# A change to a kernel

A Trainium2 kernel in raw Bass. Each change is traced through the code before it is run; then its result is given, and at the end why.

## The inputs

The reference program's inputs, by name, type and shape:

~~~text
x: float32 [6250, 512]
src: int32 [100000]
dst: int32 [100000]
L0_gnn_W1: float32 [512, 256]
L0_gnn_b1: float32 [256]
L0_gnn_W2: float32 [256, 512]
L0_gnn_b2: float32 [512]
L0_mix_kqv_w: float32 [512, 1536]
L0_mix_kqv_b: float32 [1536]
L0_mix_proj_w: float32 [512, 512]
L0_mix_proj_b: float32 [512]
L0_mix_n1_g: float32 [512]
L0_mix_n1_b: float32 [512]
L0_mix_n2_g: float32 [512]
L0_mix_n2_b: float32 [512]
L0_mix_mlp_w1: float32 [512, 512]
L0_mix_mlp_b1: float32 [512]
L0_mix_mlp_w2: float32 [512, 512]
L0_mix_mlp_b2: float32 [512]
L0_mix_w: float32 [256, 512]
L0_ffn_fc1_w: float32 [256, 512]
L0_ffn_fc1_b: float32 [256]
L0_ffn_fc2_w: float32 [256, 256]
L0_ffn_fc2_b: float32 [256]
~~~

## The kernel

This version passes the check below. Parts that the changes do not touch are left out, as marked.

~~~python
from contextlib import ExitStack
import numpy as np
import concourse.bass as bass
from concourse import mybir
F32, F32R, F16, I32, U16 = mybir.dt.float32, mybir.dt.float32r, mybir.dt.float16, mybir.dt.int32, mybir.dt.uint16
ALU, ACT = mybir.AluOpType, mybir.ActivationFunctionType
N, D, E = 6250, 512, 100000
P, NT = 125, 50
STEPS = NT // 2
HID, M, HL = 256, 256, 256
KC, KH = D // 128, HID // 128
RW = HID + 1
EDGE_ROWS, EDGE_COLS = P, E // P
COLS = 1024
PAIRS = E // 256 + NT
BP = 4
BATCHES = PAIRS // BP
RING = 3 * BP
# ... lines 19 to 25 stand in the diff
SORT = [(level, bit) for level in range(1, 18) for bit in reversed(range(level))]
def sort_ops(i):
    return sum((4 if bit == level - 1 and level < 17 else 2) + turned(k) for k, (level, bit) in enumerate(SORT[:i]))
# ... lines 29 to 35 stand in the diff
        end = at + 1
        while end < len(SORT) and end - at < per_step and not turned(end):
            end += 1
# ... lines 39 to 45 stand in the diff
    turn, second, between = 8, [10] * STEPS, 8
    start, third, lag = turn + sum(second) + between, [], 1
# ... lines 48 to 59 left out
class Step:
    def __init__(self, phase, u):
# ... lines 62 to 68 stand in the diff
def build_program(nc, d):
    ctx = ExitStack()
    with ctx:
        def sb(name, words, dt=F32):
            return ctx.enter_context(nc.sbuf_tensor("sb_" + name, [128, words], dt))
        def new_sem(name):
            return ctx.enter_context(nc.semaphore("s_" + name))
        events, counters = {}, []
        def sem(name):
            counters.append(new_sem(name))
            return counters[-1]
        def ev(name):
            if name not in events:
                events[name] = new_sem("ev_" + name)
# ... lines 83 to 96 stand in the diff
        sb("others", STEP_WORDS + CONST_WORDS - 2 * XT_WORDS)
        LATE = WEIGHTS[:, 0:LATE_WORDS]
        EDGE = WEIGHTS[:, LATE_WORDS:LATE_WORDS + EDGE_WORDS]
        ATT = WEIGHTS[:, LATE_WORDS + EDGE_WORDS:]
        def carver(region):
            at = [0]
            def take(*shape, dt=F32):
                n = int(np.prod(shape))
                words = n if dt in (F32, I32) else (n + 1) // 2
                v = region[:, at[0]:at[0] + words]
                at[0] += (words + 7) // 8 * 8
                assert at[0] <= region.shape[1] + 7, (at[0], region.shape)
                if dt is not F32:
                    v = v.bitcast(dt)
                    if dt is F16:
                        v = v[:, 0:n]
                if len(shape) == 2:
                    v = v.rearrange("p (a b) -> p a b", b=shape[1])
                elif len(shape) == 3:
                    v = v.rearrange("p (a b c) -> p a b c", b=shape[1], c=shape[2])
                return v
# ... lines 118 to 124 stand in the diff
        raw_a = carver(ATT)
        k_raw, kt_raw, folded_k = raw_a(KC, D), raw_a(KC, D), raw_a(KC, M)
        at_start = carver(ACC)
        at_start(6000)
        gnn1_raw = at_start(KC, HID)
        src_i, dst_i, src_row = at_start(EDGE_COLS, dt=I32), at_start(EDGE_COLS, dt=I32), at_start(EDGE_COLS)
        lane_row, src_key = at_start(EDGE_COLS), at_start(EDGE_COLS, dt=I32)
        at_turn = carver(ATT[:, 0:ATT_WORDS // 2])
        dst_f, src_f, pick = at_turn(COLS), at_turn(COLS), at_turn(4, PAIRS)
        key_bits = at_turn(COLS, dt=I32)
# ... lines 135 to 142 stand in the diff
        edge = carver(EDGE)
        keys = [edge(COLS), edge(COLS)]
        last_bits, last_tile, within = edge(4, dt=I32), edge(4), edge(4, NT)
        in_edge = carver(EDGE)
        iota_g, past = in_edge(PAIRS), in_edge(PAIRS, dt=F16)
# ... lines 148 to 151 left out
        ident = const(128)
        pmat = const(KH, D)
        b1_bc, bv_bc, bvp_bc, mb2_bc, b2_bc, fb2_bc = (
            const(HID), const(D), const(D), const(D), const(D), const(HL))
        bk_bc, bkw_bc, bq_bc, bqw_bc = pmat[:, 0], pmat[:, 1, 0:M], mb2_bc, b2_bc[:, 0:M]
        gram_k, gram_q, half_k, half_q = (pmat[:, 1, M + 8 * i:M + 8 * i + 4] for i in range(4))
# ... lines 158 to 160 left out
        n1g, n1b, n2g, n2b = const(KC), const(KC), const(KC), const(KC)
        kqb, m1b, f1b, mean_w = const(2 * KC), const(KC), const(2), const(128)
        iota_p = const(P)
        pair_off = const(PAIRS, dt=I32)
        sum_x, nmean, ssq = const(NT), const(NT), const(NT)
        s1, s12, sinv12, nm12, tmp_a, tmp_b = (const(NT) for _ in range(6))
# ... lines 167 to 169 left out
        after_tile, end_g, part4 = const(1), const(1), const(4)
        ks_bc = const(M)
        zero_row = const(M)
        mvs, tiny, quiet, pool_tiny = const(2, 2), const(1), const(2), const(2)
        s1_ = carver(STEP)
        s1_(2, KC, 2 * P)
        xt = s1_(2, KC, 2 * P)
        xh, xl = (v[:, :].rearrange("p (s c r) -> p s c r", s=2, c=KC) for v in (XH, XL))
        x_in = s1_(2, 2, D)
# ... lines 179 to 187 stand in the diff
        s3_ = carver(STEP)
        x3, y3, h3, gT3 = s3_(2, 2, D), s3_(2, 2, D), s3_(2, D), s3_(KC, 2 * P)
# ... lines 190 to 196 left out
        bank = [ctx.enter_context(nc.psum_tensor(f"bank{i}", [128, 512], F32)) for i in range(6)]
        BA, BB, BC, BD, BE, BF = bank
        turn_bank = ctx.enter_context(nc.psum_tensor("turn_bank", [128, COLS], F32))
        BG, BH = turn_bank[:, 0:512], turn_bank[:, 512:1024]
# ... lines 201 to 203 left out
        table = nc.dram_tensor("hidden_rows", [N, RW], F32).ap()
        y_d = nc.dram_tensor("y_rows", [N, D], F32).ap()
        z_d = nc.dram_tensor("z_rows", [N, D], F32).ap()
        chunks = lambda t: t.rearrange("(c p) n -> p c n", p=128)
        kqv = chunks(d["L0_mix_kqv_w"])
        col = lambda t: t.rearrange("(c p) -> p c", p=128)
        all_engines = sem("phase_end")
# ... lines 211 to 226 stand in the diff
            "h_rows", "h_transposed", "hT", "features", "features_copied", "r_read", "r_rows", "kp_added",
            "hk_products", "q_scaled", "q_transposed", "qT", "y_products", "y_read", "z_sums", "z_rows",
            "mlp2_products", "one_hots", "group_products", "groups_added", "x_high"))
        a_tr, a_t, a_mm = sem("acc_transposed"), sem("accT"), sem("w2_products")
        y_ok = pair("y_rows")
        with_b2, x1_ok, var_ok, rs_ok, llr, ll_tr, ll_t, f1, gl, f2, dl, xu, o_ok = (sem(n) for n in (
            "z_with_b2", "x1_rows", "x1_variances", "x1_inverse_roots", "ll_rows", "ll_transposed", "llT", "fc1",
            "gelu", "fc2", "delta", "x1_scaled", "out_rows"))
        def phase_end(eng, n):
            eng.drain().then_inc(all_engines, 1)
            eng.wait_ge(all_engines, 4 * n + 1)
        ev_fc = sem("fc_in")
        dve_self, pool_self = sem("dve_self"), sem("pool_self")
        dve_own = [sem(f"dve_own{i}") for i in range(4)]
# ... lines 241 to 262 stand in the diff
            table_v = rows(table)
# ... lines 264 to 275 stand in the diff
                sp.wait_ge(w_mm, t.g * 2 + 3)
                load_xt(passes[t.n + 2])
# ... lines 278 to 283 stand in the diff
            for t in each_step(2):
                if t.u + 2 < STEPS:
                    sp.wait_ge(v_mm, t.u + 2)
                    load_xt(passes[t.n + 2])
                store_y(t)
            sp.wait_ge(v_mm, STEPS + 1)
# ... lines 290 to 331 left out
            for t, s in ((mb2_bc, "L0_mix_mlp_b2"), (b2_bc, "L0_gnn_b2")):
                sp.dma_start(t[:, :], d[s].partition_broadcast(128)).then_inc(rows_in, 16)
            sp.dma_start(interp, chunks(d["c_interp"])).then_inc(ev_fc, 16)
            sp.dma_start(fc1_t, chunks(d["fc1_t"])).then_inc(ev_fc, 16)
            for v in range(LAST):
                late_io(v)
            for k in range(3):
# ... lines 339 to 355 stand in the diff
                inst.then_inc(pool_self, 1)
                pool.wait_ge(pool_self, pool_n[0] + 1)
            pool.memset(neg_half[:, :], -0.5)
            pool_seq(pool.memset(pos_half[:, :], 0.5))
            def row_scales(t):
                cols = slice(t.u * 2, t.u * 2 + 2)
                pool.wait_ge(st_sq, t.u + 2)
                pool.tensor_scalar(var4[0:P, 0], ssq[0:P, cols], 1.0 / D, EPS1, ALU.mult, ALU.add)
                pool_seq(pool.tensor_scalar(var4[0:P, 1], ssq[0:P, cols], (1.0 + EPS2) / D, EPS1 * EPS2, ALU.mult, ALU.add))
                pool.tensor_tensor(s1[0:P, cols], var4[0:P, 0], neg_half[0:P, :], ALU.pow)
# ... lines 366 to 394 stand in the diff
            def roots(t):
                pool.wait_ge(var_ok, t.u + 2)
                pool.tensor_tensor(rs[0:P, t.s], ve[0:P, t.s], neg_half[0:P, :], ALU.pow).then_inc(rs_ok, 1)
            for v in range(LAST):
                gathers(TURN + sum(SECOND) + BETWEEN + sum(THIRD[:v]) + RING)
                if 0 <= v - LAG + 1 < STEPS:
                    roots(each_step(0)[v - LAG + 1])
        @block.tensor
# ... lines 403 to 409 stand in the diff
                return mm
            def bias_row(row, raw):
# ... lines 412 to 419 stand in the diff
                    for k in range(KC):
                        pe.matmul(cols[:, c:c + 1], raw[:, k, c * 128:(c + 1) * 128], n1b[:, k:k + 1],
                                  start=k == 0, stop=k == KC - 1)
                for c in range(KC):
                    for k in range(KC):
                        mm = pe.matmul(folds[c // 2][:, (c % 2) * M:(c % 2 + 1) * M], raw_t[:, k, c * 128:(c + 1) * 128],
                                       wt[:, k, :], start=k == 0, stop=k == KC - 1)
                mm.then_inc(ev(name + "_raw"), 1)
            def means(name, raw, folded, bias, wt, banks):
                pe.wait_ge(ev(name + "_gained"), 1)
                mean(banks[0], raw, D)
                mean(banks[1], folded, M)
                for k in range(KC):
                    mm = pe.matmul(banks[2][:, 0:M], bias[:, k, :], wt[:, k, :], start=k == 0, stop=k == KC - 1)
                mm.then_inc(ev(name + "_mean"), 1)
            def next_step(t):
                return Step(t.phase, t.u + 1)
            def product(bk, t, m, parts, off, n):
                rhs = lambda h, c: parts[:, h, c, off:off + n].bitcast(F32R)
                for c in range(KC):
                    high, low = (v[:, t.b, c, m * P:(m + 1) * P].bitcast(F32R) for v in (xh, xl))
                    pe.matmul(bk, high, rhs(0, c), start=c == 0, stop=False)
# ... lines 442 to 483 stand in the diff
                    mm = pe.transpose(turn_bank[:, b * 128:(b + 1) * 128], keys[i % 2][:, b * 128:(b + 1) * 128], ident[:, :])
                mm.then_inc(sort_tr, 1)
            def turn_for(part):
                if part < len(SORT_PARTS) and turned(SORT_PARTS[part][0]):
                    turn_keys(SORT_PARTS[part][0])
            def sort_part(u):
# ... lines 490 to 494 left out
                elif u == SORTED + 2:
                    pe.wait_ge(ev("past"), 1)
                    pe.matmul(BH[:, 0:PAIRS], ones_h[0:NT, :], past[0:NT, :], start=True, stop=True).then_inc(ev("pe_tiles"), 1)
# ... lines 498 to 505 left out
            def phase1(t, last):
                k_products(t, 1)
                turn_for(2 * t.u)
# ... lines 509 to 514 stand in the diff
                    for m in (0, 1):
                        mm = pe.matmul((BC, BD)[k // 2][:, (k % 2) * M:(k % 2 + 1) * M],
# ... lines 517 to 523 stand in the diff
            for bk in (BC, BD):
                mm = pe.matmul(bk[:, :], zero_row[0:1, 0:128], zero_row[0:1, :].unsqueeze(1).to_broadcast([1, 2, M]), start=False, stop=True)
            mm.then_inc(ev("pe_hk"), 1)
            pe.wait_ge(kadd, STEPS + 1)
            pe.wait_ge(w_ok, STEPS * 2 + 1)
# ... lines 529 to 531 left out
            def q_products(t, m):
                if m == 0:
                    pe.wait_ge(split, t.n + 2)
                    pe.wait_ge(w_ok, t.g * 2 + 1)
                pe.wait_ge(sq, t.g * 2 + 1)
                product((BA, BG)[m][0:P, :], t, m, w2_parts, WQ, D).then_inc(k_mm, 1)
                product(BB[0:P, m * M:(m + 1) * M], t, m, w2_parts, WQW, M).then_inc(w_mm, 1)
            group_at = [0]
            def groups(count):
                for n in range(group_at[0], group_at[0] + count):
                    if n % BP == 0:
                        pe.wait_ge(hits, n // BP + 2)
                    pe.wait_ge(gathered[n % RING], 32 * (n // RING + 1))
                    if n >= 2:
# ... lines 546 to 552 stand in the diff
                banks, some = (BC, BD), SECOND[t.u] // 5
# ... lines 554 to 562 left out
                mm.then_inc(v_mm, 1)
# ... lines 564 to 587 left out
            for c in range(KC):
                bk = (BC, BD)[c // 2][:, (c % 2) * M:(c % 2 + 1) * M]
# ... lines 590 to 627 left out
            def features(t, i):
                bk = (BA, BB)[i]
# ... lines 630 to 721 left out
        def _(act):
            act.wait_ge(ev("counters_set"), 1)
            act.wait_ge(ev("consts"), 1)
            def stats(t):
                act.wait_ge(x_ld[t.b], t.loads * 16 + 17)
                act.wait_ge(st_sq, t.u + 1)
                for i in (0, 1):
                    act.activation(stat_junk[0:P, i], x_in[0:P, t.b, i], ACT.Copy,
                                   accum_out=sum_x[0:P, bass.ds(t.u * 2 + i, 1)]).then_inc(st_sum, 1)
                act.wait_ge(st_sum, t.u * 2 + 3)
                act.activation(nmean[0:P, bass.ds(t.u * 2, 2)], sum_x[0:P, bass.ds(t.u * 2, 2)], ACT.Copy,
                               scale=-1.0 / D).then_inc(st_mean, 1)
                act.wait_ge(st_mean, t.u + 2)
                for i in (0, 1):
                    mm = act.activation(stat_junk[0:P, i], x_in[0:P, t.b, i], ACT.Square, bias=nmean[0:P, bass.ds(t.u * 2 + i, 1)],
                                        accum_out=ssq[0:P, bass.ds(t.u * 2 + i, 1)])
                mm.then_inc(st_sq, 1)
            def copy_hT(t, dst):
                for i, bk in ((0, BF), (1, BG)):
                    act.wait_ge(tr, t.g * 2 + i + 2)
                    act.copy(dst[:, t.s, 2 * i:2 * i + 2, :].rearrange("p a b -> p (a b)"), bk[:, 0:500]).then_inc(h_t, 1)
            def exps(t, banks, used):
                for m in (0, 1):
                    act.wait_ge(k_mm, t.g * 2 + m + 2)
                    act.activation(kk[0:P, m], banks[m][0:P, :], ACT.Square, scale=s12[0:P, t.u * 2 + m:t.u * 2 + m + 1],
                                   accum_out=hsq[0:P, m:m + 1]).then_inc(sq, 1)
                act.wait_ge(sq, t.g * 2 + 3)
                act.activation(nxd[0:P, :], hsq[0:P, :], ACT.Copy, scale=-0.5).then_inc(nx, 1)
                act.wait_ge(nx, t.g + 2)
                used(t)
                for m in (0, 1):
                    act.wait_ge(w_ok, t.g * 2 + m + 2)
                    act.activation(kp[0:P, m], kw[0:P, m], ACT.Exp, bias=nxd[0:P, m:m + 1]).then_inc(ex, 1)
            def next_step(t):
                return Step(t.phase, t.u + 1)
            def high_parts(t, used, value):
# ... lines 758 to 782 stand in the diff
                        mm = act.copy(w2_parts[:, 0, :, off:off + n].bitcast(F32R), raw)
                    mm.then_inc(ev("qv_high"), 1)
            def phase2(t, last):
                exps(t, (BA, BG), lambda t: act.wait_ge(qn, t.u + 1))
                act.wait_ge(qt, t.u + 2)
                act.wait_ge(y_mm, t.u + 1)
                act.copy(qpT.rearrange("p a b -> p (a b)"), BF[:, 0:500]).then_inc(qtc, 1)
# ... lines 790 to 807 left out
            def copy_accT(t):
                act.wait_ge(a_tr, t.u + 2)
                act.wait_ge(a_mm, t.u + 1)
                act.copy(accT.rearrange("p a b -> p (a b)"), BF[:, 0:500]).then_inc(a_t, 1)
            def copy_llT(t):
                act.wait_ge(ll_tr, t.u + 2)
                act.wait_ge(f1, t.u + 1)
                act.copy(llT.rearrange("p a b -> p (a b)"), BC[:, 0:2 * P]).then_inc(ll_t, 1)
# ... lines 816 to 831 left out
            for v in range(LAST):
# ... lines 833 to 847 left out
                if a == 2:
                    act.wait_ge(ev("pe_fc1"), 1)
                    act.activation(fc1e.rearrange("p a b -> p (a b)"), BC[:, :], ACT.Copy, scale=0.5).then_inc(ev("a_fc1"), 1)
# ... lines 851 to 853 left out
        def _(dve):
            dve.wait_ge(ev("counters_set"), 1)
            n_self = [0]
            def seq(inst):
                n_self[0] += 1
                inst.then_inc(dve_self, 1)
                dve.wait_ge(dve_self, n_self[0] + 1)
# ... lines 861 to 902 left out
            def sort_stage(i):
# ... lines 904 to 906 left out
                dve.wait_ge(sort_ok, sort_n[0] + 1)
                a_at, b_at, target = keys[i % 2], keys[i % 2], keys[(i + 1) % 2]
                if turned(i):
# ... lines 910 to 912 left out
                    dve.wait_ge(sort_ok, sort_n[0] + 1)
# ... lines 914 to 923 left out
            def sort_stages(first, last):
                for i in range(first, last):
                    sort_stage(i)
# ... lines 927 to 929 left out
            def split_parts(raw, parts, off, n):
                high, low = (parts[:, h, :, off:off + n] for h in (0, 1))
                seq(dve.tensor_copy(high.bitcast(F32R), raw))
                seq(dve.tensor_tensor(low.bitcast(F32R), raw, high, ALU.subtract))
            def centre(raw, bk, n):
                seq(dve.tensor_tensor(raw, raw, bk[:, 0:n].unsqueeze(1).to_broadcast([128, KC, n]), ALU.subtract))
            def gain(raw):
                for k in range(KC):
                    mm = dve.tensor_scalar(raw[:, k, :], raw[:, k, :], n1g[:, k:k + 1], None, ALU.mult)
                return mm
            def low_parts(t):
                dve.wait_ge(x_high, t.n + 2)
                dve.tensor_tensor(xl[:, t.b].bitcast(F32R), xt[:, t.b], xh[:, t.b], ALU.subtract).then_inc(split, 1)
            def gains(name, raw, folded, bias, row, kq_cols, cols, row_bank, folds):
                dve.wait_ge(ev(name + "_raw"), 1)
                dve.tensor_tensor(row[:, :], row[:, :], row_bank[:, :], ALU.add)
                seq(dve.tensor_tensor(kq_cols, kq_cols, cols[:, 0:KC], ALU.add))
                for k in range(KC):
                    dve.tensor_copy(bias[:, k, :], kq_cols[:, k:k + 1].to_broadcast([128, 128]))
                for c in range(KC):
                    dve.tensor_scalar(folded[:, c, :], folds[c // 2][:, (c % 2) * M:(c % 2 + 1) * M],
                                      n1g[:, c:c + 1], None, ALU.mult)
                seq(gain(raw))
                dve.drain().then_inc(ev(name + "_gained"), 1)
            def centre_with_bias(name, raw, folded, row, w_row, gram, half, unused, banks):
                dve.wait_ge(ev(name + "_mean"), 1)
                centre(raw, banks[0], D)
                for k in range(KC):
                    mm = dve.scalar_tensor_tensor(out=unused[:, k], in0=raw[:, k, :], scalar=1.0, in1=row[:, :],
                                                  op0=ALU.mult, op1=ALU.mult, accum_out=gram[:, k:k + 1])
                seq(mm)
                seq(dve.scalar_tensor_tensor(out=unused[:, 0], in0=row[:, :], scalar=-0.5, in1=row[:, :],
                                             op0=ALU.mult, op1=ALU.mult, accum_out=half[:, 0:1]))
                dve.tensor_scalar(w_row[:, :], banks[2][:, 0:M], half[:, 0:1], None, ALU.add)
                for k in range(KC):
# ... lines 965 to 1016 stand in the diff
                def start(self, t):
                    self.t, self.n = t, 0
                def __call__(self, inst):
                    self.n += 1
                    inst.then_inc(self.sem, 1)
                def wait(self):
                    dve.wait_ge(self.sem, self.t.u * self.per + self.n + 1)
            def next_step(t):
                return Step(t.phase, t.u + 1)
            def split_x(t, used, value, own):
                dve.wait_ge(xt_ld[t.b], t.loads * 16 + 17)
                dve.wait_ge(used, value + 1)
                own(dve.tensor_copy(xh[:, t.b].bitcast(F32R), xt[:, t.b]))
                own.wait()
                dve.tensor_tensor(xl[:, t.b].bitcast(F32R), xt[:, t.b], xh[:, t.b], ALU.subtract).then_inc(split, 1)
            def kqw_rows(t, m, bk, row, ready):
                dve.wait_ge(w_mm, t.g * 2 + ready + 1)
                dve.wait_ge(ex, t.g * 2 + 1)
                dve.scalar_tensor_tensor(out=kw[0:P, m], in0=bk, scalar=s12[0:P, t.u * 2 + m:t.u * 2 + m + 1],
                                         in1=row[0:P, :], op0=ALU.mult, op1=ALU.add).then_inc(w_ok, 1)
            own1 = Chain(dve_own[0], 1)
            class Once:
                def __call__(self, inst):
# ... lines 1040 to 1046 stand in the diff
                    last_keys = sorted_keys.bitcast(I32).rearrange("p (q c) -> p q c", c=256)[:, :, 255]
                    ts(last_bits, last_keys, SRC_BITS + 7, ALU.logical_shift_right)
# ... lines 1049 to 1056 left out
                elif u == SORTED + 1:
                    dve.wait_ge(ev("pe_ends"), 1)
                    seq(dve.tensor_tensor(end_g[0:NT, :], BG[0:NT, 0:1], after_tile[0:NT, :], ALU.add))
                    dve.wait_ge(iota_in, 16)
                    dve.tensor_scalar(past[0:NT, :], iota_g[0:NT, :], end_g[0:NT, 0:1], None, ALU.is_ge).then_inc(ev("past"), 1)
                elif u == SORTED + 2:
# ... lines 1063 to 1069 left out
                    dve.drain().then_inc(ev("picks"), 1)
# ... lines 1071 to 1075 left out
                elif u == SORTED + 4:
                    dve.wait_ge(ev("pe_lanes"), 1)
                    for h, bk in ((0, BG), (1, BH)):
                        mm = dve.tensor_tensor(lane_of[:, :, h], bk[:, 0:PAIRS], tile_at, ALU.add)
                    seq(mm)
                    dve.drain().then_inc(ev("rows_listed"), 1)
# ... lines 1082 to 1095 stand in the diff
                dve.tensor_tensor(kps[0:P], kps[0:P], kp[0:P], ALU.add).then_inc(kadd, 1)
                sort_part(2 * t.u + 1)
# ... lines 1098 to 1105 left out
            def add_groups(count):
                for n in range(added[0], added[0] + count):
# ... lines 1108 to 1115 left out
                    dst = ACC[0:P, bass.ds(offs[n], RW)]
                    dve.tensor_tensor(dst, dst, (BE, BH)[n % 2][0:P, 0:RW], ALU.add).then_inc(g_add, 1)
# ... lines 1118 to 1120 left out
            dve.wait_ge(w_mm, STEPS * 2 + 1)
# ... lines 1122 to 1128 left out
            dve.drain().then_inc(ev("hk"), 1)
# ... lines 1130 to 1135 left out
            dve.drain().then_inc(ev("qv_split"), 1)
# ... lines 1137 to 1154 left out
            dve.drain().then_inc(ev("kptv"), 1)
# ... lines 1156 to 1159 left out
            dve.drain().then_inc(ev("pmat"), 1)
# ... lines 1161 to 1307 left out
def shape_constants():
    k = np.arange(128)
    c = {
        "after_tile": (k + 1).astype(np.float32)[:, None],
        "part4": (4 * k[:, None] + np.arange(4)).astype(np.float32),
        "iota_g": np.tile(np.arange(PAIRS, dtype=np.float32), (128, 1)),
        "iota_p": np.tile(np.arange(P, dtype=np.float32), (128, 1)),
# ... lines 1315 to 1342 left out
~~~

## The check

Each version is built for the chip and then run in the instruction-level simulator with its race detector on. The run must end, and the outputs must be finite and agree with the reference within bounds. A version can fail by a data race, a semaphore race, a deadlock, NaN or inf, wrong values, a read of memory that it has not written, or a refusal by the build. The simulator fills memory that was never written with NaN and refuses most reads of bytes that still belong to an earlier tile.

## Change 1, to the kernel above

~~~diff
--- before.py
+++ after.py
@@ -19,7 +19,7 @@
 DST_BITS, SRC_BITS = 13, 13
 KEY_BASE, BLANK_TILE = 1024, 60
 ROUND = 12582912.0
-WK, WKW = 0, D
+WK, WR, WKW = 0, D, D + HID
 WQ, WV, WQW = 0, D, 2 * D
 EPS1, EPS2, EPS_ATTN = 1e-5, 1e-3, 1e-8
 assert PAIRS % BP == 0 and EDGE_ROWS * EDGE_COLS == E
@@ -29,7 +29,7 @@
 def turned(i):
     level, bit = SORT[i]
     return level >= 10 and bit in (level - 1, 6)
-PRESORT = 26
+PRESORT = 15
 def sort_schedule(per_step):
     at, chunks = PRESORT, []
     while at < len(SORT):
@@ -39,7 +39,7 @@
         chunks.append((at, end))
         at = end
     return chunks
-SORT_PARTS = sort_schedule(4)
+SORT_PARTS = sort_schedule(5)
 SORTED = (len(SORT_PARTS) + 1) // 2
 assert SORTED <= STEPS - 6
 def pair_counts():
@@ -62,7 +62,7 @@
         self.phase, self.u = phase, u
         self.j, self.s = u // 2, u % 2
         self.g = u + STEPS * max(0, phase - 1)
-        self.n = u + STEPS * phase
+        self.n = self.g
         self.b, self.loads = self.n % 2, self.n // 2
 def each_step(phase):
     return [Step(phase, u) for u in range(STEPS)]
@@ -83,14 +83,12 @@
             return events[name]
         ACC = sb("acc", NT * RW)
         STEP_WORDS, CONST_WORDS = 12736, 6600
-        W1K_WORDS, WR_WORDS = 2 * KC * (D + M), 2 * KC * HID + 8
-        EDGE_WORDS, LATE_WORDS, ATT_WORDS = 2560, W1K_WORDS + WR_WORDS, 2 * KC * (2 * D + M)
+        EDGE_WORDS, LATE_WORDS, ATT_WORDS = 2560, 2 * KC * (D + HID + M), 2 * KC * (2 * D + M)
         with ExitStack() as shared:
             WEIGHTS, STEP, CONST = (shared.enter_context(nc.sbuf_tensor("sb_" + name, [128, words], F32)) for name, words in (
                 ("weights", LATE_WORDS + EDGE_WORDS + ATT_WORDS), ("step", STEP_WORDS), ("const", CONST_WORDS)))
         XT_WORDS = 2 * KC * 2 * P
-        W1_PARTS = sb("w1_parts", W1K_WORDS)
-        WR_PARTS = sb("wr_parts", WR_WORDS)
+        W1_PARTS = sb("w1_parts", LATE_WORDS)
         sb("edge_part", EDGE_WORDS)
         W2_PARTS = sb("w2_parts", ATT_WORDS)
         XH, XL = sb("x_high", XT_WORDS), sb("x_low", XT_WORDS)
@@ -118,7 +116,6 @@
             return take
         acc = ACC[:, :].rearrange("p (t f) -> p t f", f=RW)
         w1_parts = W1_PARTS[:, :].rearrange("p (h c n) -> p h c n", h=2, c=KC)
-        wr_parts = WR_PARTS[:, 0:2 * KC * HID].rearrange("p (h c n) -> p h c n", h=2, c=KC)
         w2_parts = W2_PARTS[:, :].rearrange("p (h c n) -> p h c n", h=2, c=KC)
         w2_raw = ATT[:, ATT_WORDS // 2:].rearrange("p (c n) -> p c n", c=KC)
         q_raw, v_raw, folded_q = w2_raw[:, :, WQ:WQ + D], w2_raw[:, :, WV:WV + D], w2_raw[:, :, WQW:WQW + M]
@@ -135,8 +132,7 @@
         tile_at = key_bits[:, 0:PAIRS].bitcast(F32)
         in_groups = carver(LATE)
         hit = [in_groups(2 * BP, P), in_groups(2 * BP, P)]
-        last_slots, first_slots = in_groups(2 * RING - 8, RW), carver(LATE[:, W1K_WORDS:])(8, RW)
-        slot = lambda n, h: (first_slots[:, n % RING * 2 + h] if n % RING < 4 else last_slots[:, n % RING * 2 + h - 8])
+        ring = in_groups(2 * RING, RW)
         late = carver(ATT)
         mlp1_w, mlp2_w = late(KC, D), late(KC, D)
         gnn2_w, fc1e, fc2_w, hT3 = late(KH, D), late(2, HL), late(2, HL), late(2, KC, 2 * P)
@@ -179,9 +175,10 @@
         y_out = x_in
         kk, kw, kp, kpn, kps = s1_(2, D), s1_(2, M), s1_(2, M), s1_(2, M), s1_(2, M)
         hsq, nxd, den, rden = s1_(2), s1_(2), s1_(2), s1_(2)
-        qpT, stat_junk, proj_w = s1_(KH, 2 * P), s1_(2, D), s1_(KC, D)
-        rt, junk, qt_raw = kp, kps, proj_w
+        rt, stat_junk, proj_w = s1_(2, HID), s1_(2, D), s1_(KC, D)
+        junk, qt_raw = kps, proj_w
         words = lambda v: v.rearrange("p a b -> p (a b)")
+        qpT = words(rt)[:, 0:KH * 2 * P].rearrange("p (c r) -> p c r", c=KH)
         wt = words(kk).rearrange("p (c n) -> p c n", c=KC)
         vb4, vb_k, vb_q = (words(v).rearrange("p (c n) -> p c n", c=KC) for v in (kw, kpn, kps))
         hk, kptv = x_in[:, 0].rearrange("p a (b c) -> p (a b) c", c=M), x_in[:, 1].rearrange("p a (b c) -> p (a b) c", c=M)
@@ -211,16 +208,16 @@
         pair = lambda name: [sem(name + "0"), sem(name + "1")]
         e_in, c_in, proj_in, late_in, rows_in = (sem(n) for n in (
             "edges_in", "sort_consts_in", "proj_in", "late_in", "late_rows_in"))
-        r_in, w_in, w2_in, v_in, iota_in = (new_sem(n) for n in (
-            "r_weights_in", "k_weights_in", "q_weights_in", "v_weights_in", "slot_numbers_in"))
+        gnn_in, r_in, w_in, w2_in, v_in, iota_in = (new_sem(n) for n in (
+            "r_weights_in", "norm_weights_in", "k_weights_in", "q_weights_in", "v_weights_in", "slot_numbers_in"))
         x_ld, xt_ld, x3_ld, y_ld = (pair(n) for n in ("x_in", "xT_in", "x3_in", "y_in"))
         r_st, y_st, z_st = (sem("r_stored"), *(pair(n) for n in ("y_stored", "z_stored")))
         z_ld, o_st = ([sem(f"{n}{k}") for k in range(3)] for n in ("z_in", "out_stored"))
         gathered = [new_sem(f"gathered{k}") for k in range(RING)]
         st_sum, st_mean, st_sq, scaled = (sem(n) for n in ("stat_sums", "stat_means", "stat_squares", "row_scales"))
         sort_ok, sort_tr = sem("sort_exchanges"), sem("keys_transposed")
-        split, r_mm, k_mm, w_mm, w_ok, sq, ex, nx, v_mm, kpn_ok = (sem(n) for n in (
-            "x_split", "r_products", "kq_products", "kqw_products", "kqw_rows", "kq_squared", "exps",
+        split, k_mm, w_mm, w_ok, sq, ex, nx, v_mm, kpn_ok = (sem(n) for n in (
+            "x_split", "kq_products", "kqw_products", "kqw_rows", "kq_squared", "exps",
             "square_sums", "v_products", "kp_scaled"))
         (h_rows, tr, h_t, feat, feat_c, r_up, r_ok, kadd, hk_mm, qn, qt, qtc,
          y_mm, y_read, zadd, z_ok, m_mm, hits, g_mm, g_add, x_high) = (sem(n) for n in (
@@ -241,22 +238,23 @@
         block = ctx.enter_context(nc.Block())
         @block.sync
         def _(sp):
-            for c in counters:
-                sp.sem_inc(c, 1)
-            sp.sem_inc(ev("counters_set"), 1)
-            sp.dma_start(src_i[0:P], d["src"].rearrange("(p j) -> p j", p=P)).then_inc(e_in, 16)
-            sp.dma_start(dst_i[0:P], d["dst"].rearrange("(p j) -> p j", p=P)).then_inc(e_in, 16)
-            for t, s in ((ident, "ident"), (iota_p, "iota_p"), (after_tile, "after_tile"), (part4, "part4")):
-                sp.dma_start(t[:, :], d["c_" + s]).then_inc(c_in, 16)
             def load_rows(t):
                 sp.dma_start(x_in[0:P, t.b], x_d[:, t.u * 2:t.u * 2 + 2, :]).then_inc(x_ld[t.b], 16)
             def load_xt(t):
                 sp.dma_start(xt[:, t.b].rearrange("p a b -> p (a b)"),
                              d["x_t"][:, t.u * (KC * 2 * P):(t.u + 1) * (KC * 2 * P)]).then_inc(xt_ld[t.b], 16)
-            passes = [t for phase in range(3) for t in each_step(phase)]
-            for t in passes[0:2]:
-                load_xt(t)
-                load_rows(t)
+            passes = each_step(1) + each_step(2)
+            load_xt(passes[0])
+            sp.dma_start(src_i[0:P], d["src"].rearrange("(p j) -> p j", p=P)).then_inc(e_in, 16)
+            sp.dma_start(dst_i[0:P], d["dst"].rearrange("(p j) -> p j", p=P)).then_inc(e_in, 16)
+            for c in counters:
+                sp.sem_inc(c, 1)
+            sp.sem_inc(ev("counters_set"), 1)
+            load_rows(passes[0])
+            load_xt(passes[1])
+            load_rows(passes[1])
+            for t, s in ((ident, "ident"), (iota_p, "iota_p"), (after_tile, "after_tile"), (part4, "part4")):
+                sp.dma_start(t[:, :], d["c_" + s]).then_inc(c_in, 16)
             for t, s in ((fb2_bc, d["L0_ffn_fc2_b"].partition_broadcast(128)), (n2g, col(d["L0_mix_n2_g"])),
                          (n2b, col(d["L0_mix_n2_b"])), (m1b, col(d["L0_mix_mlp_b1"])), (f1b, col(d["L0_ffn_fc1_b"]))):
                 sp.dma_start(t[:], s, allow_slow_non_contiguous=True).then_inc(rows_in, 16)
@@ -264,12 +262,6 @@
             def store_r(t):
                 sp.wait_ge(r_ok, t.u + 2)
                 sp.dma_start(table_v[:, t.u * 2:t.u * 2 + 2, :], acc[0:P, t.u * 2:t.u * 2 + 2, :]).then_inc(r_st, 16)
-            for t in each_step(0):
-                sp.wait_ge(r_mm, t.u + 2)
-                load_xt(passes[t.n + 2])
-                sp.wait_ge(st_sq, t.u + 2)
-                load_rows(passes[t.n + 2])
-                store_r(t)
             sp.wait_ge(ev("q_raw"), 1)
             sp.dma_start(proj_w, chunks(d["L0_mix_proj_w"])).then_inc(proj_in, 16)
             for t in each_step(1):
@@ -278,6 +270,7 @@
                 if t.u + 2 < STEPS:
                     sp.wait_ge(hk_mm, t.u + 2)
                     load_rows(passes[t.n + 2])
+                store_r(t)
             def store_y(t):
                 sp.wait_ge(y_ok[t.s], t.j + 2)
                 sp.dma_start(rows(y_d)[:, t.u * 2:t.u * 2 + 2, :], y_out[0:P, t.s]).then_inc(y_st[t.s], 16)
@@ -339,17 +332,22 @@
                 sp.wait_ge(o_st[k], 16 * len(range(k, STEPS, 3)) + 1)
         @block.gpsimd
         def _(pool):
-            pool.wait_ge(ev("counters_set"), 1)
             blank = float(np.array((KEY_BASE + BLANK_TILE) << (SRC_BITS + 7) | 127 << DST_BITS, np.int32).view(np.float32))
-            for odd, value in ((0, blank), (1, -blank)):
-                pool.memset(keys[0].rearrange("p (h c) -> p h c", c=2)[:, :, odd], value).then_inc(ev("blanks"), 1)
             def loads(done, pairs):
                 for t, s in pairs:
                     pool.dma_start(t, s, allow_slow_non_contiguous=True).then_inc(done, 16)
-            loads(r_in, ((gnn1_raw, chunks(d["L0_gnn_W1"])), (n1b, col(d["L0_mix_n1_b"])), (n1g, col(d["L0_mix_n1_g"])),
-                         (b1_bc, d["L0_gnn_b1"].partition_broadcast(128))))
+            loads(gnn_in, ((gnn1_raw, chunks(d["L0_gnn_W1"])),))
+            loads(r_in, ((b1_bc, d["L0_gnn_b1"].partition_broadcast(128)), (n1b, col(d["L0_mix_n1_b"])),
+                         (n1g, col(d["L0_mix_n1_g"]))))
+            pool.wait_ge(ev("counters_set"), 1)
+            for odd, value in ((0, blank), (1, -blank)):
+                pool.memset(keys[0].rearrange("p (h c) -> p h c", c=2)[:, :, odd], value).then_inc(ev("blanks"), 1)
             loads(w_in, ((k_raw, kqv[:, :, 0:D]), (kt_raw, chunks(d["kq_t"][0:D, :])), (wt, chunks(d["w_t"])),
                          (kqb, col(d["L0_mix_kqv_b"][0:2 * D])), (bk_bc, d["L0_mix_kqv_b"][0:D].partition_broadcast(128))))
+            loads(w2_in, ((q_raw, kqv[:, :, D:2 * D]), (qt_raw, chunks(d["kq_t"][D:2 * D, :])),
+                          (bq_bc, d["L0_mix_kqv_b"][D:2 * D].partition_broadcast(128))))
+            loads(v_in, ((v_raw, kqv[:, :, 2 * D:3 * D]), (bv_bc, d["L0_mix_kqv_b"][2 * D:3 * D].partition_broadcast(128)),
+                         (bvp_bc, d["L0_mix_proj_b"].partition_broadcast(128))))
             pool_n = [0]
             def pool_seq(inst):
                 pool_n[0] += 1
@@ -366,29 +364,23 @@
                 pool.tensor_tensor(sinv12[0:P, cols], var4[0:P, 1], pos_half[0:P, :], ALU.pow)
                 pool.tensor_tensor(s12[0:P, cols], var4[0:P, 1], neg_half[0:P, :], ALU.pow).then_inc(scaled, 1)
                 pool.wait_ge(scaled, t.u + 2)
-            for t in each_step(0):
+            for t in each_step(1):
+                if t.u == SORTED + 1:
+                    pool.wait_ge(sort_ok, sort_ops(len(SORT)) + 1)
+                    pool.dma_start(iota_g, d["c_iota_g"]).then_inc(iota_in, 16)
                 row_scales(t)
-                if t.u == 1:
-                    loads(w2_in, ((q_raw, kqv[:, :, D:2 * D]), (qt_raw, chunks(d["kq_t"][D:2 * D, :])),
-                                  (bq_bc, d["L0_mix_kqv_b"][D:2 * D].partition_broadcast(128))))
-                if t.u == 3:
-                    loads(v_in, ((v_raw, kqv[:, :, 2 * D:3 * D]),
-                                 (bv_bc, d["L0_mix_kqv_b"][2 * D:3 * D].partition_broadcast(128)),
-                                 (bvp_bc, d["L0_mix_proj_b"].partition_broadcast(128))))
-            pool.wait_ge(sort_ok, sort_ops(len(SORT)) + 1)
-            pool.dma_start(iota_g, d["c_iota_g"]).then_inc(iota_in, 16)
             pool.wait_ge(r_st, 16 * STEPS + 1)
             pool.wait_ge(ev("rows_listed"), 1)
             issued = [0]
             def gathers(end):
                 for n in range(issued[0], min(end, PAIRS)):
-                    if n == 4:
+                    if n == 0:
                         pool.wait_ge(w_mm, STEPS * 2 + 1)
                     if n >= RING:
                         pool.wait_ge(g_mm, n - RING + 2)
                     for h in (0, 1):
                         pool.indirect_dma_start(
-                            out=slot(n, h), out_offset=None, in_=table,
+                            out=ring[:, n % RING * 2 + h], out_offset=None, in_=table,
                             in_offset=bass.IndirectOffsetOnAxis(ap=row_of[:, n, h:h + 1], axis=0)
                             ).then_inc(gathered[n % RING], 16)
                 issued[0] = max(issued[0], min(end, PAIRS))
@@ -403,7 +395,6 @@
         def _(pe):
             pe.wait_ge(ev("counters_set"), 1)
             pe.wait_ge(ev("consts"), 1)
-            pe.wait_ge(c_in, 4 * 16 + 1)
             def mean(bk, raw, n):
                 for k in range(KC):
                     mm = pe.matmul(bk[:, 0:n], mean_w[:, :], raw[:, k, 0:n], start=k == 0, stop=k == KC - 1)
@@ -412,8 +403,8 @@
                 for k in range(KC):
                     mm = pe.matmul(row[:, :], vb4[:, k, :], raw[:, k, :], start=k == 0, stop=k == KC - 1)
                 return mm
-            pe.wait_ge(r_in, 4 * 16)
-            mean(BC, gnn1_raw, HID).then_inc(ev("gnn1_mean"), 1)
+            pe.wait_ge(gnn_in, 16)
+            mean(BA, gnn1_raw, HID).then_inc(ev("gnn1_mean"), 1)
             def raw_products(name, raw, raw_t, wt, cols, row, folds):
                 bias_row(row, raw)
                 for c in range(KC):
@@ -442,42 +433,32 @@
                     pe.matmul(bk, high, rhs(1, c), start=False, stop=False)
                     mm = pe.matmul(bk, low, rhs(0, c), start=False, stop=c == KC - 1)
                 return mm
-            def r_products(t):
-                pe.wait_ge(split, t.n + 2)
-                pe.wait_ge(r_up, max(0, t.u - 1) * 2 + 1)
-                for m in (0, 1):
-                    mm = product((BA, BB)[t.u % 2][0:P, m * HID:(m + 1) * HID], t, m, wr_parts, 0, HID)
-                mm.then_inc(r_mm, 1)
+            pe.wait_ge(w_in, 5 * 16)
+            pe.wait_ge(ev("bias_in"), 1)
+            raw_products("k", k_raw, kt_raw, wt, BC, BD, (BE, BF))
+            pe.wait_ge(w2_in, 3 * 16)
             pe.wait_ge(ev("gnn1_split"), 1)
-            for t in each_step(0):
-                r_products(t)
-                if t.u == 1:
-                    pe.wait_ge(w_in, 5 * 16)
-                    pe.wait_ge(ev("bias_in"), 1)
-                    raw_products("k", k_raw, kt_raw, wt, BC, BD, (BE, BF))
-                if t.u == 5:
-                    means("k", k_raw, folded_k, vb_k, wt, (BE, BF, BC))
-                if t.u == 9:
-                    pe.wait_ge(w2_in, 3 * 16)
-                    pe.wait_ge(ev("k_split"), 1)
-                    raw_products("q", q_raw, qt_raw, wt, BC, BD, (BE, BF))
-                if t.u == 11:
-                    pe.wait_ge(v_in, 3 * 16)
-                    bias_row(BG, v_raw).then_inc(ev("v_raw"), 1)
-                if t.u == 14:
-                    means("q", q_raw, folded_q, vb_q, wt, (BE, BF, BC))
-                    pe.wait_ge(ev("v_gained"), 1)
-                    mean(BH, v_raw, D).then_inc(ev("v_mean"), 1)
-            pe.wait_ge(ev("qv_centred"), 1)
-            for bk in (BC, BD):
-                pe.matmul(bk[:, :], zero_row[0:1, 0:128], zero_row[0:1, :].unsqueeze(1).to_broadcast([1, 2, M]), start=True, stop=False)
+            raw_products("q", q_raw, qt_raw, wt, BG, BH, (BA, BB))
+            means("k", k_raw, folded_k, vb_k, wt, (BE, BF, BD))
+            pe.wait_ge(v_in, 3 * 16)
+            bias_row(BC, v_raw).then_inc(ev("v_raw"), 1)
+            means("q", q_raw, folded_q, vb_q, wt, (BG, BH[:, 0:M], BH[:, M:2 * M]))
+            pe.wait_ge(ev("v_gained"), 1)
+            mean(BC, v_raw, D).then_inc(ev("v_mean"), 1)
+            pe.wait_ge(ev("k_split"), 1)
+            def open_sums():
+                pe.wait_ge(ev("qv_centred"), 1)
+                for bk in (BC, BD):
+                    pe.matmul(bk[:, :], zero_row[0:1, 0:128], zero_row[0:1, :].unsqueeze(1).to_broadcast([1, 2, M]),
+                              start=True, stop=False)
             def k_products(t, m):
                 if m == 0:
                     pe.wait_ge(split, t.n + 2)
                 pe.wait_ge(sq, t.g * 2 + 1)
                 product((BA, BE)[m][0:P, :], t, m, w1_parts, WK, D).then_inc(k_mm, 1)
                 pe.wait_ge(w_ok, t.g * 2 + 1)
-                product((BB, BF)[m][0:P, 0:M], t, m, w1_parts, WKW, M).then_inc(w_mm, 1)
+                pe.wait_ge(r_up, t.u * 2 + 1)
+                product((BB, BF)[m][0:P, :], t, m, w1_parts, WR, HID + M).then_inc(w_mm, 1)
             def turn_keys(i):
                 pe.wait_ge(sort_ok, sort_ops(i) + 1)
                 for b in range(8):
@@ -509,6 +490,9 @@
                 sort_part(t.u)
                 if not last:
                     k_products(next_step(t), 0)
+                turn_for(2 * t.u + 1)
+                if t.u == 0:
+                    open_sums()
                 pe.wait_ge(x_ld[t.b], t.loads * 16 + 17)
                 pe.wait_ge(kpn_ok, t.u + 2)
                 for k in range(KC):
@@ -517,7 +501,7 @@
                                        x_in[0:P, t.b, m, k * 128:(k + 1) * 128], kpn[0:P, m, :],
                                        start=False, stop=False)
                 mm.then_inc(hk_mm, 1)
-                turn_for(2 * t.u + 1)
+            pe.wait_ge(c_in, 4 * 16 + 1)
             k_products(Step(1, 0), 0)
             for t in each_step(1):
                 phase1(t, t.u == STEPS - 1)
@@ -546,7 +530,7 @@
                         pe.wait_ge(g_add, n)
                     for h in (0, 1):
                         mm = pe.matmul((BE, BH)[n % 2][0:P, 0:RW], hit[n // BP % 2][:, n % BP * 2 + h, :],
-                                       slot(n, h), start=h == 0, stop=h == 1)
+                                       ring[:, n % RING * 2 + h], start=h == 0, stop=h == 1)
                     mm.then_inc(g_mm, 1)
                 group_at[0] += count
             def phase2(t, last):
@@ -758,25 +742,23 @@
                 act.wait_ge(xt_ld[t.b], t.loads * 16 + 17)
                 act.wait_ge(used, value + 1)
                 act.copy(xh[:, t.b].bitcast(F32R), xt[:, t.b]).then_inc(x_high, 1)
-            high_parts(Step(0, 0), r_mm, 0)
-            stats(Step(0, 0))
-            for t in each_step(0):
-                if t.u + 1 < STEPS:
-                    high_parts(next_step(t), r_mm, t.u)
-                    stats(next_step(t))
-                act.wait_ge(r_up, t.u * 2 + 3)
-                act.activation(acc[0:P, t.u * 2:t.u * 2 + 2, 0:HID], rt[0:P], ACT.Relu).then_inc(r_ok, 1)
-            act.wait_ge(scaled, STEPS + 1)
-            high_parts(Step(1, 0), r_mm, STEPS - 1)
+            high_parts(Step(1, 0), w_mm, 0)
+            stats(Step(1, 0))
+            stats(Step(1, 1))
             for t in each_step(1):
                 if t.u + 1 < STEPS:
-                    high_parts(next_step(t), *((r_mm, STEPS) if t.u == 0 else (w_mm, t.u * 2)))
+                    high_parts(next_step(t), w_mm, t.u * 2)
+                act.wait_ge(scaled, t.u + 2)
                 exps(t, (BA, BE), lambda t: act.wait_ge(kadd, t.u + 1))
                 act.wait_ge(ex, t.g * 2 + 3)
                 act.wait_ge(hk_mm, t.u + 1)
                 for m in (0, 1):
                     mm = act.activation(kpn[0:P, m], kp[0:P, m], ACT.Copy, scale=s12[0:P, t.u * 2 + m:t.u * 2 + m + 1])
                 mm.then_inc(kpn_ok, 1)
+                act.wait_ge(r_up, t.u * 2 + 3)
+                act.activation(acc[0:P, t.u * 2:t.u * 2 + 2, 0:HID], rt[0:P], ACT.Relu).then_inc(r_ok, 1)
+                if 0 < t.u < STEPS - 1:
+                    stats(next_step(t))
                 if t.u == SORTED + 5:
                     act.wait_ge(ev("rows_listed"), 1)
                     for raw, off, n in ((v_raw, WV, D), (q_raw, WQ, D), (folded_q, WQW, M)):
@@ -965,52 +947,38 @@
                     mm = dve.scalar_tensor_tensor(out=folded[:, k, :], in0=folded[:, k, :], scalar=gram[:, k:k + 1],
                                                   in1=banks[1][:, 0:M], op0=ALU.subtract, op1=ALU.subtract)
                 seq(mm)
-            dve.wait_ge(r_in, 4 * 16)
+            dve.wait_ge(r_in, 3 * 16)
             for k in range(KC):
                 dve.tensor_copy(vb4[:, k, :], n1b[:, k:k + 1].to_broadcast([128, 128]))
             dve.drain().then_inc(ev("bias_in"), 1)
+            sort_stages(0, 3)
             dve.wait_ge(ev("gnn1_mean"), 1)
-            centre(gnn1_raw, BC, HID)
-            split_parts(gnn1_raw, wr_parts, 0, HID)
+            centre(gnn1_raw, BA, HID)
+            split_parts(gnn1_raw, w1_parts, WR, HID)
             seq(dve.memset(acc[0:P, :, HID:RW], 1.0))
             dve.drain().then_inc(ev("gnn1_split"), 1)
-            low_parts(Step(0, 0))
-            w1_unused = LATE[:, 0:KC * D].rearrange("p (c n) -> p c n", c=KC)
+            sort_stages(3, 8)
+            gains("k", k_raw, folded_k, vb_k, bk_bc, kqb[:, 0:KC], BC, BD, (BE, BF))
+            sort_stages(8, 13)
+            gains("q", q_raw, folded_q, vb_q, bq_bc, kqb[:, KC:2 * KC], BG, BH, (BA, BB))
+            dve.wait_ge(ev("v_raw"), 1)
+            seq(dve.tensor_tensor(bv_bc[:, :], bv_bc[:, :], BC[:, :], ALU.add))
+            dve.tensor_tensor(bvp_bc[:, :], bvp_bc[:, :], bv_bc[:, :], ALU.add)
+            seq(gain(v_raw))
+            dve.drain().then_inc(ev("v_gained"), 1)
+            low_parts(Step(1, 0))
+            w1_unused = LATE.rearrange("p (h c n) -> p h c n", h=2, c=KC)[:, 0, :, WK:WK + D]
             w2_unused = ATT[:, 0:KC * D].rearrange("p (c n) -> p c n", c=KC)
-            sort_stages(0, 2)
-            for t in each_step(0):
-                if t.u + 1 < STEPS:
-                    low_parts(Step(0, t.u + 1))
-                if 0 < t.u:
-                    sort_stages(1 + t.u, 2 + t.u)
-                if t.u == 3:
-                    gains("k", k_raw, folded_k, vb_k, bk_bc, kqb[:, 0:KC], BC, BD, (BE, BF))
-                elif t.u == 7:
-                    centre_with_bias("k", k_raw, folded_k, bk_bc, bkw_bc, gram_k, half_k, w1_unused, (BE, BF, BC))
-                    split_parts(k_raw, w1_parts, WK, D)
-                    split_parts(folded_k, w1_parts, WKW, M)
-                    dve.drain().then_inc(ev("k_split"), 1)
-                elif t.u == 11:
-                    gains("q", q_raw, folded_q, vb_q, bq_bc, kqb[:, KC:2 * KC], BC, BD, (BE, BF))
-                elif t.u == 13:
-                    dve.wait_ge(ev("v_raw"), 1)
-                    seq(dve.tensor_tensor(bv_bc[:, :], bv_bc[:, :], BG[:, :], ALU.add))
-                    dve.tensor_tensor(bvp_bc[:, :], bvp_bc[:, :], bv_bc[:, :], ALU.add)
-                    seq(gain(v_raw))
-                    dve.drain().then_inc(ev("v_gained"), 1)
-                elif t.u == 16:
-                    centre_with_bias("q", q_raw, folded_q, bq_bc, bqw_bc, gram_q, half_q, w2_unused, (BE, BF, BC))
-                    dve.wait_ge(ev("v_mean"), 1)
-                    centre(v_raw, BH, D)
-                    dve.drain().then_inc(ev("qv_centred"), 1)
-                dve.wait_ge(r_mm, t.u + 2)
-                dve.wait_ge(scaled, t.u + 2)
-                dve.wait_ge(r_ok, t.u + 1)
-                for m in (0, 1):
-                    dve.scalar_tensor_tensor(out=rt[0:P, m], in0=(BA, BB)[t.u % 2][0:P, m * HID:(m + 1) * HID],
-                                             scalar=s1[0:P, t.u * 2 + m:t.u * 2 + m + 1],
-                                             in1=b1_bc[0:P, :], op0=ALU.mult, op1=ALU.add).then_inc(r_up, 1)
-            assert PRESORT == 1 + STEPS
+            centre_with_bias("k", k_raw, folded_k, bk_bc, bkw_bc, gram_k, half_k, w1_unused, (BE, BF, BD))
+            split_parts(k_raw, w1_parts, WK, D)
+            split_parts(folded_k, w1_parts, WKW, M)
+            dve.drain().then_inc(ev("k_split"), 1)
+            sort_stages(13, PRESORT)
+            def q_and_v():
+                centre_with_bias("q", q_raw, folded_q, bq_bc, bqw_bc, gram_q, half_q, w2_unused, (BG, BH[:, 0:M], BH[:, M:2 * M]))
+                dve.wait_ge(ev("v_mean"), 1)
+                centre(v_raw, BC, D)
+                dve.drain().then_inc(ev("qv_centred"), 1)
             class Chain:
                 def __init__(self, s, per):
                     self.sem, self.per = s, per
@@ -1040,7 +1008,6 @@
                     seq(inst)
                 def wait(self):
                     pass
-            seq(dve.memset(kps[0:P], 0.0))
             def rank_part(u):
                 if u == SORTED:
                     dve.wait_ge(sort_ok, sort_n[0] + 1)
@@ -1082,14 +1049,19 @@
             def sort_part(part):
                 if part < len(SORT_PARTS):
                     sort_stages(*SORT_PARTS[part])
-            dve.wait_ge(x_high, STEPS + 2)
-            low_parts(Step(1, 0))
             for t in each_step(1):
                 own1.start(t)
+                if t.u == 0:
+                    q_and_v()
+                    seq(dve.memset(kps[0:P], 0.0))
                 if t.u + 1 < STEPS:
                     low_parts(next_step(t))
-                for m in (0, 1):
-                    kqw_rows(t, m, (BB, BF)[m][0:P, 0:M], bkw_bc, m + 1)
+                dve.wait_ge(scaled, t.u + 2)
+                for m in (0, 1):
+                    kqw_rows(t, m, (BB, BF)[m][0:P, HID:HID + M], bkw_bc, m + 1)
+                    dve.wait_ge(r_ok, t.u + 1)
+                    dve.scalar_tensor_tensor(out=rt[0:P, m], in0=(BB, BF)[m][0:P, 0:HID], scalar=s1[0:P, t.u * 2 + m:t.u * 2 + m + 1],
+                                             in1=b1_bc[0:P, :], op0=ALU.mult, op1=ALU.add).then_inc(r_up, 1)
                 sort_part(2 * t.u)
                 dve.wait_ge(ex, t.g * 2 + 3)
                 dve.wait_ge(kadd, t.u + 1)
~~~

### Trace

1. Inventory, in diff order.
 - WR=512 and WKW=768 move the R weights inside `w1_parts`. PRESORT goes 26→15 and per_step 4→5. `self.n = self.g`.
 - `W1_PARTS` takes LATE_WORDS and `WR_PARTS` goes. One `ring` replaces `slot`.
 - `rt` gets its own 512 words, and `qpT` becomes a view of it.
 - `gnn_in` is added, `r_mm` removed.
 - SP: the first DMAs precede the counter increments, the phase-0 loop goes, and `store_r` moves to phase 1.
 - Pool: loads come first, row scales run in phase 1, and `iota_g` loads at u=SORTED+1.
 - PE: the weight preparation is serial over banks BA..BH. `open_sums` is new, the R+KW product is 512 wide, and `turn_for(2u+1)` moves up.
 - ACT: `stats` and Relu move into phase 1.
 - DVE: preparation is interleaved with sort stages, `q_and_v` runs at u=0, and `rt` is computed in phase 1.

2. Space. LATE = 2·4·1024 = 8192 words (was 8200). WEIGHTS = 8192+2560+10240 = 20992. With ACC 12850, STEP 12736 and CONST 6600 the sum is 53178 words = 212712 bytes. Padding ACC to 32 bytes gives 212736, under the usable space of about 212,800 bytes (about 208 KiB), and smaller than before.
 STEP carve: 2000+2000+2048+1024+4·512+32+512+1024+2048 = 12736, an exact fit. `qpT` needs 500 of 512 words. `ring` is 24·257 = 6168 plus 2000 for `hit` = 8168 ≤ 8192.

3. Sort schedule. Stages 15..44 are unturned: 6 chunks. Levels 10, 11 and 12 split at bit 6 into 3 chunks each = 9. Levels 13 to 17 take 4 each = 20. Total 35, so SORTED = 18 and `SORTED <= STEPS - 6` holds (18 ≤ 19). Turned stages always begin a chunk. The first turned stage, 45, is chunk 6 (u=3). PRESORT 15 never needs a turn. ACT's `t.u == SORTED + 5` is 23, inside the loop.

4. Aliasing. The `shared` stack closes, so `w1_parts` reuses LATE and `w2_parts` reuses ATT, while XH/XL land on STEP's first 4000 words. Does the scratch for k destroy the R weights already split? `w1_unused` is `[:, 0, :, WK:WK + D]`, columns 0..511 only, and R sits at 512..767. No overlap; `split_parts(k_raw...)` then overwrites the scratch. `w2_unused` covers ATT words 0..2047, the old `k_raw`, dead once k is split.

5. Early DMAs on SP. `load_xt(passes[0])` adds 16 to `xt_ld[0]`, possibly before `sem_inc` adds 1. The reader waits for 17, needing both increments; the next load into that buffer is issued only after `w_mm` ≥ 3. `e_in` receives two DMAs and one increment; its wait is in left-out lines. Pool's early loads use `new_sem` semaphores, not counters.

6. Who guards n1b for PE, now that PE waits only `gnn_in`? `pe.wait_ge(ev("bias_in"), 1)` follows DVE's `r_in` wait for 48, three DMAs. DVE reads of `bk_bc` and `kqb` follow "k_raw", which PE signals after `w_in` 80. `bq_bc` and `bv_bc` follow `w2_in` and `v_in` likewise.

7. Preparation banks.
 - gnn1 mean in BA: PE waits "gnn1_split" before q raw reuses BA.
 - k raw: BC, BD, BE, BF. `means("k")` waits "k_gained", which drains DVE's reads, then writes BE, BF, BD. v's row in BC follows that same wait.
 - q raw: BG, BH, BA, BB; `means("q")` waits "q_gained". Its two groups in halves of BH are sequential. `first_mm` clears bits, not data, as the Trainium skill's PSUM page states, so the finished first half survives.
 - v mean in BC follows "v_gained".
 DVE order (k gains, q gains, v, k centre) against PE order (k raw, q raw, k means, v row, q means, v mean) has no cycle.

8. Scratch under the preparation. `wt` lies in kk; ACT first writes kk after `k_mm` ≥ 2, later in PE order than all `wt` reads. `vb4` lies in kw; DVE writes kw after `w_mm` ≥ 2. `vb_q` is kps; `memset(kps)` follows `q_and_v`, which waited "q_mean". `vb_k` is kpn, written by ACT after `k_mm`. `proj_w` is DMA'd after "q_raw".

9. Step 0 of phase 1. PE: product(0,0) into BA and BB after "k_split"; product(0,1) into BE and BF. Product(1,0) waits split ≥ 3, sq ≥ 3, w_ok ≥ 3, r_up ≥ 3. DVE at u=0: `q_and_v` (its means are already issued), low_parts(1), scaled ≥ 2, then w_ok and r_up twice with `r_ok` ≥ 1. Those supply the values of split, w_ok and r_up; ACT's squares supply sq. `open_sums` waits "qv_centred", so BC and BD are free. It precedes the first hk product, which uses start=False.

10. Middle trip, u=10. ACT: high_parts(11) waits w_mm ≥ 21, meaning step 9 has left buffer 1. Then scaled ≥ 12, whose stats ran at ACT's u=9 end. x_in(10) was loaded after hk_mm ≥ 10, which is step 8. DVE: `r_ok` ≥ 11 is ACT's step 9. Relu waits r_up ≥ 23. SP: w_mm ≥ 23, load 12; hk_mm ≥ 12, rows 12; r_ok ≥ 12, store. Are stats(t) finished before x_in(t) is replaced? st_sq→scaled→kpn_ok→hk_mm closes it. No cycle appears.

11. The moved turn. `turn_for(2u+1)` needs stages through part 2u. DVE runs `sort_part(2 * t.u)` before its `ex` wait, with no need of hk(t). Thus PE is not waiting on its own later work.

12. Last trips. `passes` has 50 entries. At phase 1 u=24, passes[26]; at phase 2 u=22, passes[49]. n=25 gives b=1, loads=12: the 13th load of that buffer, matching 1,3,...,25. Phase 2 writes BB after w_ok ≥ 51. That increment follows r_up(24, 0) on DVE, a strict FIFO by the Trainium skill's TensorE page. BF is reused after kadd ≥ 26, which follows the last `rt`.

13. Late loads. Pool reaches u=19 and waits for the full sort, which DVE finishes at u=17; DVE then needs `iota_in` at rank step 19. `iota_g` covers keys[0], and the result is in keys[153 % 2] = keys[1]. Gathers wait r_st ≥ 401 and w_mm ≥ 51 at n=0, so `ring` does not overwrite weights being read. Semaphore count: one added, one removed.

14. The R+KW product covers w1 columns 512..1023 and fills one 2 KiB bank; DVE reads 0:256 for R and 256:512 for KW, in matching order. Left-out lines could hold uses of removed names, but none is printed.

15. Forecast. No fault was met. The riskiest new access is BB/BF being overwritten while DVE still reads the R half; `pe.wait_ge(r_up, t.u * 2 + 1)` closes it. The runner-up is the k scratch, closed by the `WK:WK + D` slice. The version is expected to pass.

Verdict before the run: it passes the check (chance of passing: 83 in 100).

### Result

The version passed the check. It also gave the right result on a Trainium2 chip.

## Why change 1 passed

A near version deadlocked:

~~~text
DeadlockException: Deadlock detected!
simulate(): machine quiescent with 16 timeline(s) still parked — deadlock:
  Core 0: PL waits for ACT, ACT waits for DVE, DVE waits for PL.
  Core 0: PL is stuck at I-900 (TensorScalarPtr, k
~~~

From that version to this one:

~~~diff
--- before.py
+++ after.py
@@ -366,7 +366,8 @@
                 pool.wait_ge(scaled, t.u + 2)
             for t in each_step(1):
+                if t.u == SORTED + 1:
+                    pool.wait_ge(sort_ok, sort_ops(len(SORT)) + 1)
+                    pool.dma_start(iota_g, d["c_iota_g"]).then_inc(iota_in, 16)
                 row_scales(t)
-            pool.wait_ge(sort_ok, sort_ops(len(SORT)) + 1)
-            pool.dma_start(iota_g, d["c_iota_g"]).then_inc(iota_in, 16)
             pool.wait_ge(r_st, 16 * STEPS + 1)
             pool.wait_ge(ev("rows_listed"), 1)
~~~

The fragile place is the Pool queue. On DVE, `rank_part` at `SORTED + 1` (step 19) executes `dve.wait_ge(iota_in, 16)`, and only Pool issues the `iota_g` DMA. The same Pool loop runs `row_scales(t)`, which waits `st_sq` from ACT. ACT runs `stats(next_step(t))` at the end of a step, after waits on DVE's `w_ok`, `kadd` and `r_up`.

In the near version the DMA stood after the whole loop. DVE stopped at step 19 on `iota_in`. ACT could then not finish its next step, so a later `row_scales` on Pool never got its squares, and the DMA behind it was never issued. The message names that ring: PL waits for ACT, ACT for DVE, DVE for PL, with Pool stuck at a TensorScalarPtr, likely the first instruction of `row_scales`. By the printed waits that is likely step 21; the exact step is not shown.

The line `if t.u == SORTED + 1:` inside the loop breaks the ring. Its wait, `sort_ops(len(SORT)) + 1`, is safe: the 35 sort parts end with part 34, in DVE's step 17, which needs `scaled` only through step 17, and Pool has already issued steps 0 to 18. The rule comes from the code (an in-order instruction stream holding a wait ahead of the DMA that would release it) and is confirmed by the message.

The trace in hindsight. The forecast was right. Step 13 decided it: Pool waits at step 19, the sort ends at step 17, and `iota_in` is needed at step 19. It did not say that Pool's later `row_scales` depend on DVE through ACT, so the ring that the placement avoids was never drawn; step 15 ranked the BB/BF overwrite first instead. Recounted: 53178 words, 12736 in STEP, 35 parts, SORTED 18, 401 for `r_st`. Step 4 put XH/XL on STEP's first 4000 words without adding that XL then lies exactly on `xt`; in phase 1 the SP wait on `w_mm` before `load_xt` covers the reload over XL too, and in phase 2 its wait on `v_mm`. The pass settles step 14's doubt about removed names and step 5's left-out `e_in` wait for this check.

To carry over. When per-step work moves into a loop on a queue that also issues a one-time DMA, find the step at which another engine first waits for that DMA. Check that the issue comes before any iteration whose own inputs depend on that engine passing its wait.
